# A change to a kernel

A Trainium2 kernel in raw Bass. Each change is traced through the code before it is run; then its result is given, and at the end why.

## The inputs

From the reference program:

~~~python
kernel_name = 'mk_seq_postln_d1_jaxref_r4_6c9aba'
~~~

The reference program's inputs, by name, type and shape:

~~~text
L0_attn_x: float32 [1, 4096, 256]
L0_attn_Wq: float32 [256, 256]
L0_attn_bq: float32 [256]
L0_attn_Wk: float32 [256, 64]
L0_attn_bk: float32 [64]
L0_attn_Wv: float32 [256, 64]
L0_attn_bv: float32 [64]
L0_attn_Wo: float32 [256, 256]
L0_attn_bo: float32 [256]
L0_ffn_W_r: float32 [256, 256]
L0_ffn_W_k: float32 [256, 256]
L0_ffn_W_v: float32 [256, 256]
L0_ffn_mu_r: float32 [256]
L0_ffn_mu_k: float32 [256]
~~~

## The kernel

This version passes the check below. Parts that the changes do not touch are left out, as marked.

~~~python
from contextlib import ExitStack
import concourse.bass as bass
from concourse import mybir
F32 = mybir.dt.float32
BF16 = mybir.dt.bfloat16
ALU = mybir.AluOpType
ACT = mybir.ActivationFunctionType
AX_X = mybir.AxisListType.X
P = 128
HEADS = 16
GROUPS = 4
HPG = HEADS // GROUPS
WINDOW = 128
BLK = 128
SUB = 32
NSUB = BLK // SUB
TILE_KEYS = WINDOW + SUB
SB_BLKS = 4
SB = SB_BLKS * BLK
NTILE = GROUPS * NSUB
TPB = 3
NMAXB = -(-NTILE // TPB)
NSCORE = 2 * GROUPS
PARTS = 3
MPARTS = 2
Q_RUNS = (3, 2, 1)
K_PART = (0, 0, 0, 1, 1, 2)
NREP = sum(Q_RUNS)
VCOL = 32
MASKED = -1e30
X_BO = 3
THREE_BANKS = (1, 2, 3)
EPS = 1e-5
def attention_channel_mix(nc, x_nat, x_feat, w_first, w_rest, out):
    S, D = out.shape[1], out.shape[2]
    DH = D // HEADS
    DKV = GROUPS * DH
    DC = D // P
    NBLK = S // BLK
    NSB = S // SB
    QCH = D // P
    NCH = QCH + 1
    ROWS = NREP * DH
    SCALE = float(DH) ** -0.5
    assert 2 * DKV == P and ROWS == 96 and NBLK % SB_BLKS == 0 and NSB % 2 == 0
    N_COLS = NCH + 2 * DC
    MU_COL = NCH
    assert QCH * 2 == HPG and GROUPS * SUB == BLK
    out_blk = out.rearrange("b (t p) d -> (b t) p d", p=BLK)
    q_dram = nc.dram_tensor("q_parts", [2, SB_BLKS, QCH, PARTS, P, BLK], BF16, kind="Internal").ap()
    k_dram = nc.dram_tensor("k_parts", [PARTS, DKV, S], BF16, kind="Internal").ap()
    HEAD = 2
    SPILLS = 16 * PARTS * QCH
    FEWER = SPILLS - 16 * QCH * (SB_BLKS - HEAD)
    K_STACKS = 16 * NREP
    Q_STACKS = 16 * len(Q_RUNS)
    WINDOW_OPS = 4
    MAX_IN = 16 * MPARTS
    with ExitStack() as ctx:
        def sb(name, shape, dt=F32):
            return ctx.enter_context(nc.sbuf_tensor(name, shape, dt))
        def bank(name, dt=F32):
            return ctx.enter_context(nc.psum_tensor(name, [P, 512], dt))
        def sem(name):
            return ctx.enter_context(nc.semaphore(name))
# ... lines 66 to 68 left out
        first_f = sb("first_f", [P, NSUB, TILE_KEYS])
        first_mask = sb("first_mask", [P, NSUB, TILE_KEYS], BF16)
        first = sb("first", [P, N_COLS + DC * NCH * P])
        small_cols = first[:, 0:N_COLS]
# ... lines 73 to 85 left out
        parts = sb("parts", [P, NCH, PARTS, SB], BF16)
        qs = sb("qs", [P, 2, SB_BLKS, HPG, GROUPS, BLK], BF16)
        ks = sb("ks", [P, 2, GROUPS, WINDOW + SB], BF16)
        vals = sb("vals", [P, 2, SB_BLKS, GROUPS, VCOL])
        q_tiles = sb("q_tiles", [P, 2, NTILE, HPG * SUB], BF16)
        windows = sb("windows", [P, 2, GROUPS, NSUB, TILE_KEYS], BF16)
        neg_max = sb("neg_max", [P, NTILE])
        max_parts = sb("max_parts", [P, NTILE, MPARTS], BF16)
        max_rows = sb("max_rows", [P, 2, SUB], BF16)
        probs = sb("probs", [P, 2, NSCORE, HPG * BLK])
        att_t = sb("att_t", [P, HPG * BLK])
# ... lines 97 to 128 left out
        s_masks = sem("s_masks")
        s_zero = sem("s_zero")
        s_idle = sem("s_idle")
        s_first = sem("s_first")
        s_restw = sem("s_restw")
        s_x = [sem("s_x0"), sem("s_x1")]
        s_xbo = sem("s_xbo")
        s_xt = [sem("s_xt0"), sem("s_xt1")]
        s_proj = sem("s_proj")
        s_pcp = sem("s_pcp")
        s_vtr = sem("s_vtr")
        s_val = sem("s_val")
        s_hi = sem("s_hi")
        s_rest = sem("s_rest")
        s_mid = sem("s_mid")
        s_lo = sem("s_lo")
        s_spill_k = sem("s_spill_k")
        s_spill_q = sem("s_spill_q")
        s_stack = sem("s_stack")
        s_stack0 = sem("s_stack0")
        s_tiles = sem("s_tiles")
        h_x = sem("h_x")
        h_proj = sem("h_proj")
        h_hi = sem("h_hi")
        h_pcp = sem("h_pcp")
        h_rest = sem("h_rest")
        h_mid = sem("h_mid")
        h_lo = sem("h_lo")
        h_spill_k = sem("h_spill_k")
        h_spill_q = sem("h_spill_q")
        h_stack_k = sem("h_stack_k")
        h_stack_q = sem("h_stack_q")
        s_ones = sem("s_ones")
        s_stack_k = sem("s_stack_k")
        s_window = sem("s_window")
        s_window_v = sem("s_window_v")
        s_maxsc = sem("s_maxsc")
        s_max = sem("s_max")
        s_mx = sem("s_mx")
        s_maxrow = sem("s_maxrow")
        s_maxin = sem("s_maxin")
        s_score = sem("s_score")
        s_exp = sem("s_exp")
        s_prob = sem("s_prob")
        s_av = sem("s_av")
        s_att_t = sem("s_att_t")
        s_atr = sem("s_atr")
        s_recip = sem("s_recip")
        s_att = sem("s_att")
        s_ctr = sem("s_ctr")
        s_att_c = sem("s_att_c")
        s_wo_ps = sem("s_wo_ps")
        s_y1 = sem("s_y1")
        s_ln1 = sem("s_ln1")
        s_rstd1 = sem("s_rstd1")
        s_shift1 = sem("s_shift1")
        s_x2 = sem("s_x2")
        s_x2tr = sem("s_x2tr")
        s_x2t = sem("s_x2t")
        s_x2p = sem("s_x2p")
        s_diff = sem("s_diff")
        s_mix = sem("s_mix")
        s_r = sem("s_r")
        s_k = sem("s_k")
        s_tanh = sem("s_tanh")
        s_relu = sem("s_relu")
# ... lines 195 to 203 left out
        def later(t, n):
            return not isinstance(t, int) or t >= n
        def at(j, par, d):
            return (j + d) % SB_BLKS, par ^ ((j + d) // SB_BLKS & 1)
        head = slice(0, HEAD * BLK)
        def cols(s):
            return slice(HEAD * BLK if s == 0 else 0, SB)
        def sliding(par, j, g, n):
            src = ks[0:ROWS, par, g:g + n, j * BLK:j * BLK + TILE_KEYS]
            (lanes, rows), (g_step, _), (k_step, _) = src.ap
            return bass.AP(src.tensor, src.offset,
                           [[lanes, rows], [g_step, n], [k_step * SUB, NSUB], [k_step, TILE_KEYS]])
        def head_bank(m):
            return (gen0, gen1, av_ps)[m]
        def loaded(s, par):
            return s * 8 + 16 - 8 * par
        def scored(t, i):
            if isinstance(t, int) and t == 0:
                return i // 2 + 1
            return t * NSCORE - NSCORE // 2 + i + 1
        def max_bank(t, j, i):
            if j in THREE_BANKS and later(t, 2):
                return (max_ps[0], max_ps[1], proj_ps)[i % 3]
            return max_ps[i % 2]
        LAST = NBLK - 1
        FIN = NBLK - 4
        def value_bank(u):
            return proj_ps if u == LAST else av_ps
        def r_bank(u):
            return max_ps[1] if u >= FIN else gen0
        def k_bank(u):
            return max_ps[0] if u >= FIN else gen0
        block = ctx.enter_context(nc.Block())
        def run(eng, start, step, finish):
            def superblock(s, par, left=2):
                for j in range(SB_BLKS if left else SB_BLKS - 1):
                    step(s, j, par, project=left > 0, coming=left > 1, maxima=left > 0 or j < SB_BLKS - 1,
                         scores=True)
            start()
            superblock(0, 0)
            for s in range(1, NSB - 3):
                superblock(s, s % 2)
            for left in (2, 1, 0):
                superblock(NSB - 1 - left, (NSB - 1 - left) % 2, left)
            finish()
        def behind(t, j, scores, n):
            return later(t, n) and (scores or j - n < SB_BLKS)
        @block.sync
        def _(sp):
            def load_x(s, par):
                if later(s, 2):
                    sp.wait_ge(s_proj, (s - 1) * NCH)
                    sp.nop(nofuse=True)
                sp.dma_start(x_t[:, par, :, cols(s)], x_feat[s][:, :, cols(s)]).then_inc(s_xt[par], 16)
            def load_rows(s, par):
                if later(s, 2):
                    sp.wait_ge(s_xbo, (s - 1) * SB_BLKS)
                    sp.nop(nofuse=True)
                sp.dma_start(x_in[:, par], x_nat[s]).then_inc(s_x[par], 16)
            def spill_q(s, par, m):
                sp.wait_ge(s_lo, s * NCH + m + 2)
                sp.nop(nofuse=True)
                if s == 0:
                    for j in range(HEAD, SB_BLKS):
                        sp.dma_start(q_dram[0, j, m].rearrange("a p t -> p a t"),
                                     parts[:, 1 + m, :, j * BLK:(j + 1) * BLK]).then_inc(s_spill_q, 16)
                else:
                    for a in range(PARTS):
                        sp.dma_start(q_dram[par, :, m, a].rearrange("j p t -> p j t"),
                                     parts[:, 1 + m, a, :].rearrange("p (j t) -> p j t", t=BLK)).then_inc(s_spill_q, 16)
            def spill_k(s):
                sp.wait_ge(s_lo, s * NCH + 1)
                sp.nop(nofuse=True)
                c = cols(s)
                sp.dma_start(k_dram[:, :, bass.ds(s * SB + c.start, SB - c.start)].rearrange("a p t -> p a t"),
                             parts[0:DKV, 0, :, c]).then_inc(s_spill_k, 16)
            def stack_k(s, par):
                sp.wait_ge(s_spill_k, s * 16 + 16)
                if later(s, 2):
                    sp.wait_ge(s_score, scored(s * SB_BLKS - SB_BLKS - 1, NSCORE - 1))
                sp.nop(nofuse=True)
                for r in range(NREP):
                    src = k_dram[K_PART[r]].rearrange("(g d) t -> d g t", d=DH)
                    if not later(s, 1):
                        sp.dma_start(ks[r * DH:(r + 1) * DH, par, :, WINDOW + HEAD * BLK:], src[:, :, HEAD * BLK:SB]).then_inc(s_stack_k, 16)
                    else:
                        sp.dma_start(ks[r * DH:(r + 1) * DH, par],
                                     src[:, :, bass.ds(s * SB - WINDOW, WINDOW + SB)]).then_inc(s_stack_k, 16)
            def stack_q(s, par, blocks, done):
                sp.wait_ge(s_spill_q, s * SPILLS + SPILLS - FEWER)
                if later(s, 2):
                    sp.wait_ge(s_score, scored(s * SB_BLKS - SB_BLKS - 1, NSCORE - 1))
                for i, n in enumerate(Q_RUNS):
                    row = sum(Q_RUNS[:i]) * DH
                    sp.dma_start(qs[row:row + n * DH, par, blocks].rearrange("r j (m x) g t -> r (j m) (x g t)", m=QCH),
                                 q_dram[par, blocks, :, 0:n].rearrange("j m a (d y) t -> (a d) (j m) (y t)", d=DH)
                                 ).then_inc(done, 16)
            def head_spill_k():
                sp.wait_ge(h_lo, 1)
                sp.nop(nofuse=True)
                sp.dma_start(k_dram[:, :, head].rearrange("a p t -> p a t"), parts[0:DKV, 0, :, head]).then_inc(h_spill_k, 16)
            def head_spill_q(m):
                sp.wait_ge(h_lo, m + 2)
                sp.nop(nofuse=True)
                for j in range(HEAD):
                    sp.dma_start(q_dram[0, j, m].rearrange("a p t -> p a t"),
                                 parts[:, 1 + m, :, j * BLK:(j + 1) * BLK]).then_inc(h_spill_q, 16)
            def head_stack_k():
                sp.wait_ge(h_spill_k, 16)
                sp.nop(nofuse=True)
                for r in range(NREP // 2):
                    sp.dma_start(ks[r * DH:(r + 1) * DH, 0, :, WINDOW:WINDOW + HEAD * BLK],
                                 k_dram[K_PART[r], :, head].rearrange("(g d) t -> d g t", d=DH)).then_inc(h_stack_k, 16)
            def max_in(t, j, par):
                sp.wait_ge(s_maxrow, t + 1)
                sp.nop(nofuse=True)
                for a in range(MPARTS):
                    sp.dma_start(qs[ROWS + a:ROWS + a + 1, par, j].rearrange("a h g t -> a (h g t)"),
                                 max_rows[a::MPARTS, j % 2]).then_inc(s_maxin, 16)
            def store(t, buf):
                sp.wait_ge(s_out, t + 1)
                sp.nop(nofuse=True)
                sp.dma_start(out_blk[t], out_t[:, buf]).then_inc(s_store[buf], 16)
            def load_head():
                sp.dma_start(x_t[:, 0, :, head], x_feat[0][:, :, head]).then_inc(h_x, 16)
            def start():
                load_head()
                load_x(0, 0)
                load_x(1, 1)
                sp.dma_start(rest_w[:, :], w_rest).then_inc(s_restw, 16)
                head_spill_k()
                head_spill_q(0)
                head_spill_q(1)
                head_stack_k()
                spill_k(0)
                spill_q(0, 0, 0)
                spill_q(0, 0, 1)
                stack_k(0, 0)
                max_in(0, 0, 0)
                stack_q(0, 0, slice(HEAD, SB_BLKS), s_stack)
                spill_k(1)
            def step(s, j, par, project, coming, maxima, scores):
                t = s * SB_BLKS + j
                if j == 3 and s + 3 < NSB:
                    load_x(s + 3, 1 - par)
                ahead = project and later(s, 1)
                if ahead and j == 0:
                    spill_k(s + 1)
                    spill_q(s + 1, 1 - par, 0)
                    stack_k(s + 1, 1 - par)
                if maxima:
                    max_in(t + 1, *at(j, par, 1))
                if ahead and j == 0:
                    spill_q(s + 1, 1 - par, 1)
                if s == 0 and j == 0:
                    stack_k(1, 1)
                    spill_q(1, 1, 0)
                if s == 0 and j == 1:
                    spill_q(1, 1, 1)
                if project and j == 2:
                    stack_q(s + 1, 1 - par, slice(1, SB_BLKS), s_stack)
                if project and j == 1:
                    stack_q(s + 1, 1 - par, slice(0, 1), s_stack0)
                if coming and j == 3:
                    load_rows(s + 2, par)
                if project and j == 1:
                    if s == 0:
                        load_x(2, 0)
                        load_rows(1, 1)
                if behind(t, j, scores, 5):
                    store(t - 5, (j - 5) % 2)
            def finish():
                for u in range(LAST - 5, NBLK):
                    store(u, u % 2)
                for buf in range(2):
                    sp.wait_ge(s_store[buf], 16 * (NBLK // 2) + 1)
                    sp.nop(nofuse=True)
            run(sp, start, step, finish)
        @block.gpsimd
        def _(pool):
            def x_plus_bo(u):
                s, par, j = u // SB_BLKS, u // SB_BLKS % 2, u % SB_BLKS
                if u >= X_BO:
                    pool.wait_ge(s_y1, u - X_BO + 1)
                if u == 0:
                    pool.wait_ge(s_restw, 16)
                if j == 0:
                    pool.wait_ge(s_x[par], loaded(s, par))
                nc.gpsimd.tensor_tensor(x_bo[:, u % X_BO], x_in[:, par, j], bo_b, ALU.add).then_inc(s_xbo, 1)
            def low_part(s, m):
                pool.wait_ge(s_mid, s * NCH + m + 1)
                c = cols(s)
                nc.gpsimd.tensor_tensor(parts[:, m, 2, c], rest[:, m, c], parts[:, m, 1, c], ALU.subtract).then_inc(s_lo, 1)
            def head_low(m):
                pool.wait_ge(h_mid, m + 1)
                nc.gpsimd.tensor_tensor(parts[:, m, 2, head], rest[:, m, head], parts[:, m, 1, head], ALU.subtract).then_inc(h_lo, 1)
            def mask(t, i, buf):
                pool.wait_ge(s_exp, scored(t, i))
                pool.nop(nofuse=True)
                v = probs[:, buf, i].rearrange("p (h q) -> p h q", q=BLK)
                sign = 1 if i % 2 else -1
                nc.gpsimd.affine_select(out=v, in_=v, compare_op=ALU.is_ge if i % 2 else ALU.is_gt, fill=0.0,
                                        base=0, pattern=[[0, HPG], [sign, BLK]],
                                        channel_multiplier=-sign).then_inc(s_prob, 1)
            def rstd(u, var, mv, out_, shift, ready, done, shifted):
                pool.wait_ge(ready, u * 3 + 3)
                nc.gpsimd.tensor_tensor(out_[:, :], var[:, :], minus_half[:, :], ALU.pow).then_inc(done, 1)
                pool.wait_ge(done, u + 1)
                nc.gpsimd.tensor_scalar(shift[:, :], mv[:, 0:1], out_[:, 0:1], -1.0, ALU.mult,
                                        ALU.mult).then_inc(shifted, 1)
            def first_rstd(u):
                rstd(u, var1, mv1, rstd1, shift1, s_ln1, s_rstd1, s_shift1)
            def second_rstd(u):
                b = u % 2
                rstd(u, var2[b], mv2[b], rstd2[b], shift2[b], s_ln2, s_rstd2, s_shift2)
            def difference(u):
                pool.wait_ge(s_x2t, u + 1)
                if u:
                    pool.wait_ge(s_mix, u * 4)
                if u and u % SB_BLKS == 0:
                    pool.wait_ge(s_x2p, u // SB_BLKS)
                k0 = u % SB_BLKS * BLK
                nc.gpsimd.tensor_tensor(diff[:, :, :], x2_t[:, :, k0 + 1:k0 + 1 + BLK], x2_t[:, :, k0:k0 + BLK],
                                        ALU.subtract).then_inc(s_diff, 1)
            def constants():
# ... lines 429 to 434 left out
                pool.wait_ge(s_ident, 1)
                nc.gpsimd.affine_select(out=edge_f[ROWS:P, 0], in_=edge_f[ROWS:P, 0], compare_op=ALU.is_gt, fill=MASKED,
                                        base=0, pattern=[[1, SUB]], channel_multiplier=-1).then_inc(s_const, 1)
                nc.gpsimd.affine_select(out=edge_f[ROWS:P, 1], in_=edge_f[ROWS:P, 1], compare_op=ALU.is_ge, fill=MASKED,
                                        base=0, pattern=[[-1, SUB]], channel_multiplier=1).then_inc(s_const, 1)
                pool.wait_ge(s_const, 5)
                nc.gpsimd.memset(first_f[:, :, :], 0.0).then_inc(s_const, 1)
                pool.wait_ge(s_const, 6)
                nc.gpsimd.affine_select(out=first_f[:, :, :], in_=first_f[:, :, :], compare_op=ALU.is_ge, fill=MASKED,
                                        base=-WINDOW, pattern=[[SUB, NSUB], [1, TILE_KEYS]],
                                        channel_multiplier=0).then_inc(s_const, 1)
            def ones(par):
                if par:
                    pool.wait_ge(s_lo, NCH)
                else:
                    pool.wait_ge(h_lo, NCH)
                nc.gpsimd.memset(ks[ROWS:P, par], 1.0).then_inc(s_ones, 1)
                pool.wait_ge(s_ones, par + 1)
            def start():
                constants()
                head_low(0)
                head_low(1)
                head_low(2)
                ones(0)
                low_part(0, 0)
                low_part(0, 1)
                low_part(0, 2)
                ones(1)
                low_part(1, 0)
            def step(s, j, par, project, coming, maxima, scores):
                t = s * SB_BLKS + j
                ahead = project and later(s, 1)
# ... lines 467 to 526 left out
        def _(act):
            def high_part(s, m, ps=None):
                act.wait_ge(s_proj, s * NCH + m + 1)
                if later(s, 1):
                    if m:
                        act.wait_ge(s_spill_q, s * SPILLS - FEWER)
                        if s == 1:
                            act.wait_ge(h_spill_q, 16 * QCH * HEAD)
                    else:
                        act.wait_ge(s_spill_k, s * 16)
                        if s == 1:
                            act.wait_ge(h_spill_k, 16)
                c = cols(s)
                nc.scalar.activation(parts[:, m, 0, c], (ps or proj_ps)[:, c], ACT.Identity,
                                     bias=small_cols[:, m:m + 1]).then_inc(s_hi, 1)
                if m == 0:
                    if later(s, 1):
                        act.wait_ge(s_vtr, s)
                    nc.scalar.activation(kv_proj[:, c], (ps or proj_ps)[:, c], ACT.Identity,
                                         bias=small_cols[:, 0:1]).then_inc(s_pcp, 1)
            def middle_part(s, m):
                act.wait_ge(s_rest, s * NCH + m + 1)
                c = cols(s)
                nc.scalar.copy(parts[:, m, 1, c], rest[:, m, c]).then_inc(s_mid, 1)
            def head_high(m):
                if m == 0:
                    act.wait_ge(s_first, 16)
                act.wait_ge(h_proj, m + 1)
                nc.scalar.activation(parts[:, m, 0, head], head_bank(m)[:, head], ACT.Identity,
                                     bias=small_cols[:, m:m + 1]).then_inc(h_hi, 1)
                if m == 0:
                    nc.scalar.activation(kv_proj[:, head], head_bank(m)[:, head], ACT.Identity,
                                         bias=small_cols[:, 0:1]).then_inc(h_pcp, 1)
            def head_middle(m):
                act.wait_ge(h_rest, m + 1)
                nc.scalar.copy(parts[:, m, 1, head], rest[:, m, head]).then_inc(h_mid, 1)
            def exps(t, i, buf):
                act.wait_ge(s_score, scored(t, i))
                if i <= 1 and later(t, 2):
                    act.wait_ge(s_av, t - 1)
                nc.scalar.activation(probs[:, buf, i], score_ps[i % 2][:, :], ACT.Exp, scale=SCALE).then_inc(s_exp, 1)
            def window_copy(t, s, j, par, half):
                if half == 0:
                    if t == 0:
                        act.wait_ge(s_zero, 1)
                        act.wait_ge(h_stack_k, K_STACKS)
                    elif t == HEAD or j == 0:
                        act.wait_ge(s_stack_k, s * K_STACKS + K_STACKS)
                    if later(t, 2):
                        act.wait_ge(s_maxsc, (t - 1) * NMAXB)
                g, n = GROUPS // WINDOW_OPS * half, GROUPS // WINDOW_OPS
                nc.scalar.copy(windows[0:ROWS, j % 2, g:g + n], sliding(par, j, g, n)).then_inc(s_window, 1)
            def att_t_copy(u):
                act.wait_ge(s_av, u + 1)
                nc.scalar.copy(att_t[:, :], value_bank(u)[:, :]).then_inc(s_att_t, 1)
            def att_c_copy(u):
                act.wait_ge(s_ctr, u + 1)
                nc.scalar.copy(att_c[:, :, :],
                               value_bank(u)[:, 0:D].rearrange("p (c q) -> p c q", q=BLK)).then_inc(s_att_c, 1)
            def first_norm(u):
                act.wait_ge(s_shift1, u + 1)
                if u >= 3:
                    act.wait_ge(s_x2tr, u - 2)
                    act.wait_ge(s_y2, u - 2)
                nc.scalar.activation(x2[:, u % 3], y1[:, :], ACT.Identity, bias=shift1[:, 0:1],
                                     scale=rstd1[:, 0:1]).then_inc(s_x2, 1)
            def x2_t_copy(u):
                act.wait_ge(s_x2tr, u + 1)
                if u >= SB_BLKS:
                    act.wait_ge(s_mix, (u - 2) * 4)
                k0 = 1 + u % SB_BLKS * BLK
                nc.scalar.copy(x2_t[:, :, k0:k0 + BLK],
                               gen1[:, 0:DC * BLK].rearrange("p (c q) -> p c q", q=BLK)).then_inc(s_x2t, 1)
            def tanh(u):
                act.wait_ge(s_r, u + 1)
                if u >= FIN:
                    act.wait_ge(s_gated, u)
                nc.scalar.activation(tanh_r[:, :], r_bank(u)[:, 0:D], ACT.Tanh, scale=0.5).then_inc(s_tanh, 1)
            def relu(u):
                act.wait_ge(s_k, u + 1)
                nc.scalar.activation(relu_k[:, :, :], k_bank(u)[:, 0:DC * BLK].rearrange("p (c q) -> p c q", q=BLK),
                                     ACT.Relu).then_inc(s_relu, 1)
            def square(u):
                act.wait_ge(s_relu, u + 1)
                nc.scalar.activation(act_k[:, :, :], relu_k[:, :, :], ACT.Square).then_inc(s_act_k, 1)
            def second_norm(u):
                act.wait_ge(s_shift2, u + 1)
                if u >= 2:
                    act.wait_ge(s_store[u % 2], 16 * (u // 2) + 1)
                nc.scalar.activation(out_t[:, u % 2], y2[u % 2][:, :], ACT.Identity, bias=shift2[u % 2][:, 0:1],
                                     scale=rstd2[u % 2][:, 0:1]).then_inc(s_out, 1)
            def head_stack_k():
                act.wait_ge(h_spill_k, 16)
                for r in range(NREP // 2, NREP):
                    act.dma_start(ks[r * DH:(r + 1) * DH, 0, :, WINDOW:WINDOW + HEAD * BLK],
                                  k_dram[K_PART[r], :, head].rearrange("(g d) t -> d g t", d=DH)).then_inc(h_stack_k, 16)
            def head_stack_q():
                act.wait_ge(h_spill_q, 16 * QCH * HEAD)
                for i, n in enumerate(Q_RUNS):
                    row = sum(Q_RUNS[:i]) * DH
                    act.dma_start(qs[row:row + n * DH, 0, 0:HEAD].rearrange("r j (m x) g t -> r (j m) (x g t)", m=QCH),
                                  q_dram[0, 0:HEAD, :, 0:n].rearrange("j m a (d y) t -> (a d) (j m) (y t)", d=DH)
                                  ).then_inc(h_stack_q, 16)
            def first_rows():
                act.dma_start(x_in[:, 0], x_nat[0]).then_inc(s_x[0], 16)
            def loads():
                act.dma_start(first[:, :], w_first).then_inc(s_first, 16)
                act.wait_ge(s_const, 1)
                nc.scalar.activation(warm[:, :], minus_half[:, :], ACT.Exp)
            def start():
                loads()
                head_high(0)
                head_high(1)
                head_middle(0)
                head_high(2)
                head_middle(1)
                head_middle(2)
                high_part(0, 0, proj_ps)
                high_part(0, 1, max_ps[0])
                middle_part(0, 0)
                head_stack_k()
                head_stack_q()
                high_part(0, 2, max_ps[1])
                middle_part(0, 1)
                middle_part(0, 2)
                window_copy(0, 0, 0, 0, 0)
                window_copy(0, 0, 0, 0, 1)
                high_part(1, 0, gen0)
                high_part(1, 1, gen1)
                window_copy(1, 0, 1, 0, 0)
                window_copy(1, 0, 1, 0, 1)
                first_rows()
                middle_part(1, 0)
            def step(s, j, par, project, coming, maxima, scores):
                t = s * SB_BLKS + j
                ahead = project and later(s, 1)
                f1, f2, f3, f5 = (behind(t, j, scores, n) for n in (1, 2, 3, 5))
                more = maxima and (project or j < SB_BLKS - 2)
                s2 = s if j < SB_BLKS - 2 else s + 1
                j2, p2 = at(j, par, 2)
                if ahead and j == 0:
                    middle_part(s + 1, 1)
                if more:
                    window_copy(t + 2, s2, j2, p2, 0)
                if coming and j == 3:
                    high_part(s + 2, 0)
                if scores and t:
                    exps(t, 0, j % 2)
                if scores:
                    exps(t, 1, j % 2)
                if scores and t:
                    exps(t, 2, j % 2)
                if scores:
                    exps(t, 3, j % 2)
                if more:
                    window_copy(t + 2, s2, j2, p2, 1)
                    window_copy(t + 2, s2, j2, p2, 2)
                if f1:
                    att_t_copy(t - 1)
                if f2:
                    first_norm(t - 2)
                if scores and t:
                    exps(t, 4, j % 2)
                if f3:
                    tanh(t - 3)
                if scores:
                    exps(t, 5, j % 2)
                if coming and j == 3:
                    middle_part(s + 2, 0)
                if more:
                    window_copy(t + 2, s2, j2, p2, 3)
                if f5:
                    second_norm(t - 5)
                if ahead and j == 0:
                    high_part(s + 1, 2)
                if scores and t:
                    exps(t, 6, j % 2)
                if coming and j == 3:
                    high_part(s + 2, 1)
                if f3:
                    relu(t - 3)
                    square(t - 3)
                if scores:
                    exps(t, 7, j % 2)
                if f2:
                    x2_t_copy(t - 2)
                if ahead and j == 0:
                    middle_part(s + 1, 2)
                if f1:
                    att_c_copy(t - 1)
                if s == 0 and j == 0:
                    high_part(1, 2, av_ps)
                    middle_part(1, 1)
                    middle_part(1, 2)
            def finish():
                exps(LAST, 0, LAST % 2)
                exps(LAST, 1, LAST % 2)
                first_norm(LAST - 2)
                exps(LAST, 2, LAST % 2)
                att_t_copy(LAST - 1)
                exps(LAST, 3, LAST % 2)
# ... lines 728 to 759 left out
        def _(dve):
            def rest_part(s, m, ps=None):
                dve.wait_ge(s_hi, s * NCH + m + 1)
                if m == 0:
                    dve.wait_ge(s_pcp, s + 1)
                if later(s, 1):
                    dve.wait_ge(s_lo, s * NCH - NCH + m + 1)
                c = cols(s)
                nc.vector.scalar_tensor_tensor(out=rest[:, m, c], in0=(ps or proj_ps)[:, c],
                                               scalar=small_cols[:, m:m + 1], in1=parts[:, m, 0, c],
                                               op0=ALU.add, op1=ALU.subtract).then_inc(s_rest, 1)
            def head_rest(m):
                dve.wait_ge(h_hi, m + 1)
                if m == 0:
                    dve.wait_ge(h_pcp, 1)
                nc.vector.scalar_tensor_tensor(out=rest[:, m, head], in0=head_bank(m)[:, head],
                                               scalar=small_cols[:, m:m + 1], in1=parts[:, m, 0, head],
                                               op0=ALU.add, op1=ALU.subtract).then_inc(h_rest, 1)
            def val_copy(s, par):
                dve.wait_ge(s_vtr, s + 1)
                if later(s, 2):
                    dve.wait_ge(s_av, s * SB_BLKS - 3)
                nc.vector.tensor_copy(vals[:, par, :, :, 0:DH],
                                      proj_ps[:, 0:SB].rearrange("p (j x g d) -> p j x g d", x=2, g=GROUPS, d=DH)[:, :, 1]
                                      ).then_inc(s_val, 1)
            def tile_q(t, s, j, par):
                if t == 0:
                    dve.wait_ge(h_stack_q, Q_STACKS)
                elif j == 0:
                    dve.wait_ge(s_stack0, s * Q_STACKS)
                elif j == (HEAD if s == 0 else 1):
                    dve.wait_ge(s_stack, s * Q_STACKS + Q_STACKS)
                nc.vector.tensor_copy(q_tiles[0:ROWS, j % 2].rearrange("r n (h q) -> r n h q", q=SUB),
                                      qs[0:ROWS, par, j].rearrange("r h g (n q) -> r (g n) h q", q=SUB)
                                      ).then_inc(s_tiles, 1)
            def tile_max(t, j, i):
                n = min(TPB, NTILE - TPB * i)
                dve.wait_ge(s_maxsc, t * NMAXB + i + 1)
                nc.vector.tensor_reduce(neg_max[:, TPB * i:TPB * i + n],
                                        max_bank(t, j, i)[:, 0:n * TILE_KEYS].rearrange("p (n k) -> p n k", k=TILE_KEYS),
                                        AX_X, ALU.max, negate=True).then_inc(s_max, 1)
            def turn_max(t, j):
                dve.wait_ge(s_max, t * NMAXB + NMAXB)
                nc.vector.tensor_copy(max_parts[:, :, 0], neg_max[:, :]).then_inc(s_mx, 1)
                dve.wait_ge(s_mx, t * 2 + 1)
                nc.vector.tensor_tensor(max_parts[:, :, 1], neg_max[:, :], max_parts[:, :, 0], ALU.subtract).then_inc(s_mx, 1)
                dve.wait_ge(s_mx, t * 2 + 2)
                if later(t, 2):
                    dve.wait_ge(s_maxin, t * MAX_IN - MAX_IN)
                nc.vector.transpose(max_rows[:, j % 2], max_parts[:, :, :].rearrange("p n a -> p (n a)")).then_inc(s_maxrow, 1)
            def moments(u, y, y_done, stats, mv, var, done):
                dve.wait_ge(y_done, u + 1)
                nc.vector.bn_stats(stats[:, :], y[:, :]).then_inc(done, 1)
                dve.wait_ge(done, u * 3 + 1)
                dve.nop(nofuse=True)
                nc.vector.bn_aggr(mv[:, :], stats[:, :]).then_inc(done, 1)
                dve.wait_ge(done, u * 3 + 2)
                nc.vector.tensor_scalar(var[:, :], mv[:, 1:2], EPS, None, ALU.add).then_inc(done, 1)
            def token_before(u):
                if u and u % SB_BLKS == 0:
                    dve.wait_ge(s_x2t, u)
                    nc.vector.tensor_copy(x2_t[:, :, 0:1], x2_t[:, :, SB:SB + 1]).then_inc(s_x2p, 1)
            def mixed(u, w):
                dve.wait_ge(s_diff, u + 1)
                if u:
                    dve.wait_ge(s_k if w else s_r, u)
                k0 = u % SB_BLKS * BLK
                for c in range(DC):
                    nc.vector.scalar_tensor_tensor(
                        out=mix[:, w, c], in0=diff[:, c],
                        scalar=small_cols[:, MU_COL + w * DC + c:MU_COL + w * DC + c + 1],
                        in1=x2_t[:, c, k0:k0 + BLK], op0=ALU.mult, op1=ALU.add).then_inc(s_mix, 1)
            def gate(u):
                dve.wait_ge(s_v, u + 1)
                dve.wait_ge(s_tanh, u + 1)
                nc.vector.scalar_tensor_tensor(out=gated[:, :], in0=tanh_r[:, :], scalar=1.0,
                                               in1=gen0[:, 0:D], op0=ALU.add, op1=ALU.mult).then_inc(s_gated, 1)
            def second_residual(u):
                dve.wait_ge(s_gated, u + 1)
                dve.wait_ge(s_x2, u + 1)
                if u >= 2:
                    dve.wait_ge(s_out, u - 1)
                nc.vector.scalar_tensor_tensor(out=y2[u % 2][:, :], in0=gated[:, :], scalar=0.5,
                                               in1=x2[:, u % 3], op0=ALU.mult, op1=ALU.add).then_inc(s_y2, 1)
                moments(u, y2[u % 2], s_y2, stats2, mv2[u % 2], var2[u % 2], s_ln2)
            def normalise(u):
                dve.wait_ge(s_atr, u + 1)
                acc = value_bank(u)[:, :].rearrange("p (h g v) -> p h g v", h=HPG, v=VCOL)
                rc = recip[:, :].rearrange("p (h g v) -> p h g v", h=HPG, v=1)
                nc.vector.reciprocal(rc, acc[:, :, :, DH:DH + 1]).then_inc(s_recip, 1)
                dve.wait_ge(s_recip, u + 1)
                if u:
                    dve.wait_ge(s_ctr, u)
                nc.vector.tensor_tensor(att[:, :].rearrange("p (g h v) -> p h g v", g=GROUPS, v=DH),
                                        acc[:, :, :, 0:DH], rc.to_broadcast([P, HPG, GROUPS, DH]),
                                        ALU.mult).then_inc(s_att, 1)
            def first_residual(u):
                dve.wait_ge(s_wo_ps, u + 1)
                dve.wait_ge(s_xbo, u + 1)
                if u:
                    dve.wait_ge(s_x2, u)
                nc.vector.tensor_tensor(y1[:, :], gen1[:, 0:D], x_bo[:, u % X_BO],
                                        ALU.add).then_inc(s_y1, 1)
                moments(u, y1, s_y1, stats1, mv1, var1, s_ln1)
            def constants():
                nc.vector.memset(idle_rows[:, :], 0.0).then_inc(s_idle, 1)
                nc.vector.memset(windows[ROWS:P].rearrange("r b g n k -> r (b g n) k")[:, :, SUB:WINDOW], 0.0).then_inc(s_masks, 1)
                nc.vector.memset(ks[0:ROWS, 0, :, 0:WINDOW], 0.0).then_inc(s_zero, 1)
                dve.wait_ge(s_ident, 1)
                nc.vector.tensor_copy(ident_b[:, :], ident[:, :]).then_inc(s_masks, 1)
# ... lines 870 to 879 left out
            def fills():
                nc.vector.memset(vals[:, :, :, :, DH:DH + 1], 1.0).then_inc(s_zero, 1)
                nc.vector.memset(vals[:, :, :, :, DH + 1:], 0.0).then_inc(s_zero, 1)
                nc.vector.memset(x2_t[:, :, 0:1], 0.0).then_inc(s_zero, 1)
                for buf in range(2):
                    nc.vector.memset(out_t[:, buf, 0:1], 0.0).then_inc(s_store[buf], 1)
            def mask_copy():
                dve.wait_ge(s_const, 7)
                nc.vector.tensor_copy(first_mask[:, :, :], first_f[:, :, :]).then_inc(s_masks, 1)
            def window_half(t):
                dve.wait_ge(h_stack_k, K_STACKS)
                g = GROUPS // 2
                nc.vector.tensor_copy(windows[0:ROWS, t, g:], sliding(0, t, g, GROUPS - g)).then_inc(s_window_v, 1)
            def start():
                constants()
# ... lines 895 to 914 left out
                rest_part(1, 0, gen0)
            def step(s, j, par, project, coming, maxima, scores):
                t = s * SB_BLKS + j
                ahead = project and later(s, 1)
# ... lines 919 to 984 left out
            run(dve, start, step, finish)
        @block.tensor
        def _(pe):
            def head_chunk(m):
                if m == 0:
                    pe.wait_ge(s_first, 16)
                    pe.wait_ge(h_x, 16)
                for c in range(DC):
                    ins = nc.tensor.matmul(head_bank(m)[:, head], wqkv[:, c, m * P:(m + 1) * P], x_t[:, 0, c, head],
                                           start=(c == 0), stop=(c == DC - 1))
                ins.then_inc(h_proj, 1)
            def project_chunk(s, m, par, ps=None):
                if m == 0:
# ... lines 998 to 1000 left out
                    if later(s, 2):
                        pe.wait_ge(s_max, (s - 1) * SB_BLKS * NMAXB)
                elif ps is None:
                    pe.wait_ge(s_rest, s * NCH + m)
                    if m == 1:
                        pe.wait_ge(s_pcp, s + 1)
                    if m == 2 and later(s, 2):
                        pe.wait_ge(s_max, ((s - 1) * SB_BLKS + 2) * NMAXB)
                if s == 1:
                    pe.wait_ge(h_rest, m + 1)
                q = cols(s)
                for c in range(DC):
                    ins = nc.tensor.matmul((ps or proj_ps)[:, q], wqkv[:, c, m * P:(m + 1) * P], x_t[:, par, c, q],
                                           start=(c == 0), stop=(c == DC - 1))
                ins.then_inc(s_proj, 1)
            def v_turn(s):
                pe.wait_ge(s_pcp, s + 1)
                if s == 0:
                    pe.wait_ge(s_ident, 1)
                    pe.wait_ge(h_pcp, 1)
                if s == 1:
                    pe.wait_ge(s_val, 1)
                else:
                    pe.wait_ge(s_rest, s * NCH + (NCH if later(s, 1) else 1))
                if later(s, 2):
                    pe.wait_ge(s_max, ((s - 1) * SB_BLKS + 3) * NMAXB)
                for b in range(SB_BLKS):
                    ins = nc.tensor.transpose(proj_ps[:, b * BLK:(b + 1) * BLK],
                                              kv_proj[:, b * BLK:(b + 1) * BLK], ident[:, :])
                ins.then_inc(s_vtr, 1)
            def max_scores(t, j, par, i, s=0, project=False):
                if t == 0 and i == 0:
                    pe.wait_ge(s_zero, 4)
                    pe.wait_ge(s_masks, 9)
                if i == 0:
                    pe.wait_ge(s_tiles, t + 1)
                    if not later(t, 2):
                        pe.wait_ge(s_window, (t + 1) * WINDOW_OPS // 2)
                        pe.wait_ge(s_window_v, t + 1)
                    else:
                        pe.wait_ge(s_window, (t + 1) * WINDOW_OPS - WINDOW_OPS)
                    if later(t, 1):
                        pe.wait_ge(s_max, t * NMAXB - 1)
                elif i == 1:
                    if later(t, 1):
                        pe.wait_ge(s_max, t * NMAXB)
                elif j in THREE_BANKS and later(t, 2):
                    if i == 2:
                        if project and later(s, 1) and j == 1:
                            pe.wait_ge(s_rest, s * NCH + NCH + 2)
                        elif project and later(s, 1) and j == 2:
                            pe.wait_ge(s_rest, s * NCH + 2 * NCH)
                        else:
                            pe.wait_ge(s_val, s + 2 if project else s + 1)
                    elif i > 2:
                        pe.wait_ge(s_max, t * NMAXB + i - 2)
                elif i >= 2:
                    pe.wait_ge(s_max, t * NMAXB + i - 1)
                tiles = range(TPB * i, min(TPB * (i + 1), NTILE))
                out_ps = max_bank(t, j, i)[:, 0:len(tiles) * TILE_KEYS]
                for k, tile in enumerate(tiles):
                    g, n = tile // NSUB, tile % NSUB
                    dst = out_ps[:, k * TILE_KEYS:(k + 1) * TILE_KEYS]
                    if not later(t, 1):
                        nc.tensor.matmul(dst, ident_b[:, :], first_mask[:, n], start=(k == 0), stop=False,
                                         skip_group_check=True)
                    ins = nc.tensor.matmul(dst, q_tiles[:, j % 2, tile], windows[:, j % 2, g, n],
                                           start=(k == 0 and later(t, 1)), stop=(k == len(tiles) - 1), skip_group_check=True)
                ins.then_inc(s_maxsc, 1)
            def score(t, j, par, i):
                g = i // 2
                if t == 0 and i == 1:
                    pe.wait_ge(s_ones, 2)
                if i == 0 or (i == 1 and not later(t, 1)):
                    pe.wait_ge(s_maxin, t * MAX_IN + MAX_IN)
                if later(t, 1):
                    pe.wait_ge(s_exp, scored(t, i) - 2)
                elif i > 1:
                    pe.wait_ge(s_exp, scored(t, i) - 1)
                k0 = j * BLK + (WINDOW if i % 2 else 0)
                nc.tensor.matmul(score_ps[i % 2][:, :].rearrange("p (h q) -> p h q", q=BLK),
                                 ks[0:ROWS + MPARTS, par, g, k0:k0 + BLK], qs[0:ROWS + MPARTS, par, j, :, g, :],
                                 start=True, stop=True).then_inc(s_score, 1)
            def values(t, j, par, half):
                if t == LAST:
                    pe.wait_ge(s_prob, scored(t, NSCORE - 2 + half))
                elif half == 0:
                    pe.wait_ge(s_prob, scored(t, NSCORE - 1))
                    if later(t, 1):
                        pe.wait_ge(s_att_c, t)
                if t == 0:
                    pe.wait_ge(s_rest, 2 * NCH)
                jk, pk = at(j, par, half - 1)
                if half or later(t, 1):
                    for g in range(GROUPS):
                        ins = nc.tensor.matmul(value_bank(t)[g * VCOL:(g + 1) * VCOL, :], vals[:, pk, jk, g, :],
                                               probs[:, j % 2, 2 * g + half], start=(half == 0 or not later(t, 1)),
                                               stop=(half == 1), skip_group_check=True)
                if half:
                    ins.then_inc(s_av, 1)
            def keep_running(out_ps, n):
                pe.wait_ge(s_idle, 1)
                for _ in range(n):
                    nc.tensor.matmul(out_ps[:, :], idle_rows[:, 0:P], idle_rows[:, :], start=True, stop=True)
            def second_product(u):
                pe.wait_ge(s_act_k, u + 1)
                if u >= FIN:
                    pe.wait_ge(s_gated, u)
                for c in range(DC):
                    ins = nc.tensor.matmul(gen0[:, 0:D], act_k[:, c], w_t[:, 2, c], start=(c == 0),
                                           stop=(c == DC - 1))
                ins.then_inc(s_v, 1)
            def turn_x2(u):
                pe.wait_ge(s_x2, u + 1)
                for c in range(DC):
                    ins = nc.tensor.transpose(gen1[:, c * BLK:(c + 1) * BLK], x2[:, u % 3, c * P:(c + 1) * P],
                                              ident[:, :])
                ins.then_inc(s_x2tr, 1)
            def turn_back(u):
                pe.wait_ge(s_att_t, u + 1)
                for h in range(HPG):
                    ins = nc.tensor.transpose(value_bank(u)[:, h * P:(h + 1) * P], att_t[:, h * BLK:(h + 1) * BLK],
                                              ident[:, :])
                ins.then_inc(s_atr, 1)
            def turn_attention(u):
                pe.wait_ge(s_att, u + 1)
                for c in range(DC):
                    ins = nc.tensor.transpose(value_bank(u)[:, c * BLK:(c + 1) * BLK], att[:, c * P:(c + 1) * P],
                                              ident[:, :])
                ins.then_inc(s_ctr, 1)
            def r_product(u):
                if u >= FIN:
                    pe.wait_ge(s_mix, u * 4 + 4)
                    pe.wait_ge(s_max, NBLK * NMAXB)
                    pe.wait_ge(s_tanh, u)
                else:
# ... lines 1137 to 1143 left out
            def k_product(u):
                if u >= FIN:
                    pe.wait_ge(s_mix, u * 4 + 2)
                    pe.wait_ge(s_max, NBLK * NMAXB)
                    pe.wait_ge(s_relu, u)
                else:
# ... lines 1150 to 1156 left out
            def output_product(u):
                if u == 0:
                    pe.wait_ge(s_restw, 16)
                pe.wait_ge(s_att_c, u + 1)
                if u:
                    pe.wait_ge(s_x2t, u)
                for c in range(DC):
                    ins = nc.tensor.matmul(gen1[:, 0:D], att_c[:, c], wo[:, c], start=(c == 0),
                                           stop=(c == DC - 1))
                ins.then_inc(s_wo_ps, 1)
            def start():
# ... lines 1168 to 1185 left out
                v_turn(1)
            def step(s, j, par, project, coming, maxima, scores):
                t = s * SB_BLKS + j
                ahead = project and later(s, 1)
# ... lines 1190 to 1283 left out
def _columns(a, n):
    return a.reshape(n, P).T
def kernel(**inputs):
# ... lines 1287 to 1289 left out
    def given(name):
        return np.asarray(inputs[name])
    x = given("L0_attn_x")
    B, S, D = x.shape
    DH = D // HEADS
    NSB, DC = B * S // SB, D // P
    x_nat = x.reshape(NSB, SB_BLKS, P, D).transpose(0, 2, 1, 3)
    x_feat = x.reshape(NSB, SB, DC, P).transpose(0, 3, 2, 1)
    def by_lane(a):
        return a.reshape(a.shape[:-1] + (GROUPS, 2, 2, DH)).swapaxes(-4, -3).swapaxes(-3, -1).reshape(a.shape)
# ... lines 1300 to 1310 left out
    for name, a in (("x_nat", x_nat), ("x_feat", x_feat), ("w_first", w_first), ("w_rest", w_rest)):
        arrays[name] = np.ascontiguousarray(a)
        args.append(nc.dram_tensor(name, a.shape, mybir.dt.from_np(a.dtype), kind="ExternalInput").ap())
    args.append(nc.dram_tensor("out_0", x.shape, F32, kind="ExternalOutput").ap())
# ... lines 1315 to 1318 left out
~~~

## The check

Each version is built for the chip and then run in the instruction-level simulator with its race detector on. The run must end, and the outputs must be finite and agree with the reference within bounds. A version can fail by a data race, a semaphore race, a deadlock, NaN or inf, wrong values, a read of memory that it has not written, or a refusal by the build. The simulator fills memory that was never written with NaN and refuses most reads of bytes that still belong to an earlier tile.

## Change 1, to the kernel above

~~~diff
--- before.py
+++ after.py
@@ -161,6 +161,7 @@
         s_ones = sem("s_ones")
         s_stack_k = sem("s_stack_k")
         s_window = sem("s_window")
+        s_window_d = sem("s_window_d")
         s_window_v = sem("s_window_v")
         s_maxsc = sem("s_maxsc")
         s_max = sem("s_max")
@@ -320,6 +321,17 @@
                 for a in range(MPARTS):
                     sp.dma_start(qs[ROWS + a:ROWS + a + 1, par, j].rearrange("a h g t -> a (h g t)"),
                                  max_rows[a::MPARTS, j % 2]).then_inc(s_maxin, 16)
+            def window_load(t, s, j, par):
+                if t == HEAD or j == 0:
+                    sp.wait_ge(s_stack_k, s * K_STACKS + K_STACKS)
+                sp.wait_ge(s_maxsc, (t - 1) * NMAXB)
+                sp.nop(nofuse=True)
+                for g in range(GROUPS):
+                    src = ks[0:ROWS, par, g, j * BLK:j * BLK + TILE_KEYS]
+                    (lanes, rows), (k_step, _) = src.ap
+                    sp.dma_start(windows[0:ROWS, j % 2, g],
+                                 bass.AP(src.tensor, src.offset, [[lanes, rows], [k_step * SUB, NSUB], [k_step, TILE_KEYS]])
+                                 ).then_inc(s_window_d, 16)
             def store(t, buf):
                 sp.wait_ge(s_out, t + 1)
                 sp.nop(nofuse=True)
@@ -347,6 +359,8 @@
                 if j == 3 and s + 3 < NSB:
                     load_x(s + 3, 1 - par)
                 ahead = project and later(s, 1)
+                if maxima and (project or j < SB_BLKS - 2):
+                    window_load(t + 2, s if j < SB_BLKS - 2 else s + 1, *at(j, par, 2))
                 if ahead and j == 0:
                     spill_k(s + 1)
                     spill_q(s + 1, 1 - par, 0)
@@ -566,14 +580,9 @@
                     act.wait_ge(s_av, t - 1)
                 nc.scalar.activation(probs[:, buf, i], score_ps[i % 2][:, :], ACT.Exp, scale=SCALE).then_inc(s_exp, 1)
             def window_copy(t, s, j, par, half):
-                if half == 0:
-                    if t == 0:
-                        act.wait_ge(s_zero, 1)
-                        act.wait_ge(h_stack_k, K_STACKS)
-                    elif t == HEAD or j == 0:
-                        act.wait_ge(s_stack_k, s * K_STACKS + K_STACKS)
-                    if later(t, 2):
-                        act.wait_ge(s_maxsc, (t - 1) * NMAXB)
+                if half == 0 and t == 0:
+                    act.wait_ge(s_zero, 1)
+                    act.wait_ge(h_stack_k, K_STACKS)
                 g, n = GROUPS // WINDOW_OPS * half, GROUPS // WINDOW_OPS
                 nc.scalar.copy(windows[0:ROWS, j % 2, g:g + n], sliding(par, j, g, n)).then_inc(s_window, 1)
             def att_t_copy(u):
@@ -661,13 +670,8 @@
                 t = s * SB_BLKS + j
                 ahead = project and later(s, 1)
                 f1, f2, f3, f5 = (behind(t, j, scores, n) for n in (1, 2, 3, 5))
-                more = maxima and (project or j < SB_BLKS - 2)
-                s2 = s if j < SB_BLKS - 2 else s + 1
-                j2, p2 = at(j, par, 2)
                 if ahead and j == 0:
                     middle_part(s + 1, 1)
-                if more:
-                    window_copy(t + 2, s2, j2, p2, 0)
                 if coming and j == 3:
                     high_part(s + 2, 0)
                 if scores and t:
@@ -678,9 +682,6 @@
                     exps(t, 2, j % 2)
                 if scores:
                     exps(t, 3, j % 2)
-                if more:
-                    window_copy(t + 2, s2, j2, p2, 1)
-                    window_copy(t + 2, s2, j2, p2, 2)
                 if f1:
                     att_t_copy(t - 1)
                 if f2:
@@ -693,8 +694,6 @@
                     exps(t, 5, j % 2)
                 if coming and j == 3:
                     middle_part(s + 2, 0)
-                if more:
-                    window_copy(t + 2, s2, j2, p2, 3)
                 if f5:
                     second_norm(t - 5)
                 if ahead and j == 0:
@@ -1038,7 +1037,7 @@
                         pe.wait_ge(s_window, (t + 1) * WINDOW_OPS // 2)
                         pe.wait_ge(s_window_v, t + 1)
                     else:
-                        pe.wait_ge(s_window, (t + 1) * WINDOW_OPS - WINDOW_OPS)
+                        pe.wait_ge(s_window_d, (t - 1) * 16 * GROUPS)
                     if later(t, 1):
                         pe.wait_ge(s_max, t * NMAXB - 1)
                 elif i == 1:
~~~

### Trace

1. Diff in order.
- New semaphore `s_window_d`.
- SP gains `window_load(t, s, j, par)`: four DMAs from `ks[0:ROWS, par, g, ...]` into `windows[0:ROWS, j % 2, g]`, 16 increments each.
- The SP step calls it for block t+2, ahead of `spill_k`, `stack_k` and `max_in`.
- ACT's `window_copy` keeps only the waits for t = 0. Its `s_stack_k` and `s_maxsc` waits go.
- The ACT step loses all four quarter copies and `more`, `s2`, `j2`, `p2`.
- PE `max_scores` for t >= 2 waits `s_window_d` >= `(t - 1) * 16 * GROUPS` instead of `s_window`.

2. Operand shapes. `ks` is [128, 2, 4, 640] bf16, from `WINDOW + SB` = 640. Integer indices for par and g leave two dims, which matches the unpacking `(lanes, rows), (k_step, _)`. The source is [96 lanes], [step 32, count 4], [step 1, count 160]. The destination slice is [96, 4, 160]. For j = 3 the source starts at 384 and its last element is 384 + 96 + 159 = 639, inside the row. Later dims stay in the partition, the dtype is equal, and both sides are SBUF. Source rows overlap, which the Trainium skill's DMA page allows for a source; the destination names each element once. The queue is SP, so the plain copy is legal. Each lane gives four 320-byte runs, far below the descriptor limit. No buffer is added.

3. Call indices. At step t = 0, j = 0 the call is `window_load(2, 0, 2, 0)`. At step 2 (j = 2) it is `window_load(4, 1, 0, 1)`, since `at(2, 0, 2)` gives (0, 1). In the last superblock, `project` is false and j = 0, 1 load its blocks 2 and 3, so LAST is the final load. Each block from 2 to LAST is loaded once. Blocks 0 and 1 keep ACT copies: `s_window` reaches 2 and 4, matching `(t + 1) * WINDOW_OPS // 2`, and `s_window_v` is unchanged.

4. Counts. One block adds 4 * 16 = 64. PE waits 64 for t = 2, 128 for t = 3, 640 for t = 11. Block t is the (t-1)th load, so the totals are reachable and no wait is short or unreachable.

5. Is `ks` filled before the read? For t = 2 SP waits `s_stack_k` >= 96, the six DMAs of `stack_k(0, 0)`. The columns 256 to 383 come from the head stacks counted by `h_stack_k`. SP does not wait for that semaphore with 96 here, but it waits `s_maxsc` >= 6. That needs `max_scores(0)`, which waited `s_window` >= 2, whose copies followed `act.wait_ge(h_stack_k, K_STACKS)`. Closed. For t = 4 SP waits 192 at step 2, and `stack_k(1, 1)` was issued by SP in step 0. For t = 8 it waits 288 at step 6, with `stack_k(2, 0)` issued at step 4.

6. Do later reads of `ks` lose the ordering that the removed ACT waits gave? `score` reads `ks` behind `s_maxin`, which follows `s_maxrow`, the reductions and `max_scores`. That last now waits on `s_window_d`, whose DMAs follow SP's `s_stack_k` wait. The chain survives by another route.

7. Write after read on `windows`. `window_load(t)` writes slot t % 2 after `s_maxsc` >= (t-1)*6, which is blocks 0 to t-2 finished (NMAXB = ceil(16/3) = 6). For t = 2 this is 6, for t = 5 it is 24. The previous user of the slot is block t-2, so this closes. It also places the earlier write of the slot before the new one, since block t-2 waited for its load or copies.

8. Write after read on `ks`. `stack_k(s, par)` for s = 2 waits `scored(3, 7)`. Score 3 follows the maximum of block 3, and PE waited for that block's window load. The DMA's read is finished before the overwrite.

9. Could SP block itself? In step t, `window_load(t + 2)` wants maximum scores through block t. The preceding `max_in(t)` already waited `s_maxrow` >= t+1, hence those scores. The `s_stack_k` waits concern DMAs issued earlier on SP. Nothing `window_load` waits for is issued behind it, so no cycle appears in printed lines.

10. Neighbours left on ACT. `exps` waits `s_score` and `s_av`; `att_t_copy` waits `s_av`; `high_part` waits `s_spill_k`, `s_spill_q`, `s_vtr`; `x2_t_copy` waits `s_mix`. Each names its own producer, and none rests on the removed `s_maxsc` wait in the printed text.

11. Can the PE wait be met by other increments? The first pair is load 2 and load 3. Step 0: SP issues load 2 (increments up to 64), then `max_in(1)` waits `s_maxrow` >= 2. That depends on `max_scores(1)`, which reads windows slot 1, not load 2. Then `stack_k(1, 1)` waits `s_spill_k` and `spill_q` waits `s_lo`; no printed line waits `s_window_d` on SP. Step 1: load 3 waits `s_maxsc` >= 12, blocks 0 and 1 only, so it may be issued with load 2 still in flight. PE's wait for block 2 is `s_window_d` >= 64, and it stands after `max_scores(1)`.

12. Numbers: load 2 may have landed 56 of its 64 increments, and load 3's DMAs may have delivered 8. The total is 64 and PE reads slot 0 while part of load 2 is missing. The Trainium skill's DMA page says that completion is not FIFO per issuing engine and that two DMAs in flight sharing one semaphore can fill each other's count; one semaphore per in-flight slot is needed. Sharing the SP queue therefore gives no order.

13. Does a middle trip close it? At step 9, load 11 waits `s_maxsc` >= 60, blocks 0 to 9. Block 9 waited for load 9 (count 512). Load 10 was issued at step 8 and is consumed only by `max_scores(10)`, whose threshold is 576. Load 11 takes the counter from 576 to 640. `max_in(9)` does not depend on load 10. For loads whose target j is 0, the extra wait is on `s_stack_k`, again not on load t-1. At the last pair, load LAST-1 and load LAST stand the same way.

14. Could PE's wait always have passed before load 3 is issued? The order of calls in the PE step is partly left out. It does not matter: load 3 is released by the last increment of `max_scores(1)`, and the block 2 wait is a later instruction on PE, with no edge from it to SP. Contrast `s_stack` and `s_stack0`, split so that block 0's wait does not share a counter with the DMAs that follow, and `s_store`, `s_x`, `s_xt`, split by buffer.

15. Weighing. Shapes, counts, slot reuse, `ks` ordering and progress all close. What stays open is `s_window_d`: two blocks' DMAs share it and the first one's wait is unordered with the second's increments, likely on every trip from block 2 onward. Stale windows would be its consequence on some schedules. The forecast is a semaphore race, met first at PE's wait for 64 or the like.

Verdict before the run: it fails with a semaphore race (chance of passing: 10 in 100).

### Result

The version failed with a semaphore race.

~~~text
SemaphoreRace: SP (I-128) increments semaphore 139:s_window_d from 64 to 80 and is not ordered after PE (I-5558)'s wait for it >= 64, which can be met by SP (I-105) (incremented it to 16), SP (I-106) (incremented it to 32), SP (I-107) (incremented it to 48), SP (I-108) (incremented it to 64) and also by SP (I-106) (incremented it to 32), SP (I-107) (incremented it to 48), SP (I-108) (incremented it to 64) and this update: on hardware the wait may pass after either.
~~~

## Trying a fix

Steps 11 to 14 of the trace found it. SP I-105 to I-108 are load 2, I-128 is load 3's first DMA, and PE I-5558 is block 2's wait for 64 on `s_window_d`. The repair must give each `windows` slot its own semaphore and count.

~~~diff
--- before.py
+++ after.py
@@ -162,5 +162,5 @@
         s_stack_k = sem("s_stack_k")
         s_window = sem("s_window")
-        s_window_d = sem("s_window_d")
+        s_window_d = [sem("s_window_d0"), sem("s_window_d1")]
         s_window_v = sem("s_window_v")
         s_maxsc = sem("s_maxsc")
@@ -332,5 +332,5 @@
                     sp.dma_start(windows[0:ROWS, j % 2, g],
                                  bass.AP(src.tensor, src.offset, [[lanes, rows], [k_step * SUB, NSUB], [k_step, TILE_KEYS]])
-                                 ).then_inc(s_window_d, 16)
+                                 ).then_inc(s_window_d[j % 2], 16)
             def store(t, buf):
                 sp.wait_ge(s_out, t + 1)
@@ -1038,5 +1038,5 @@
                         pe.wait_ge(s_window_v, t + 1)
                     else:
-                        pe.wait_ge(s_window_d, (t - 1) * 16 * GROUPS)
+                        pe.wait_ge(s_window_d[j % 2], (t - j % 2) * 8 * GROUPS)
                     if later(t, 1):
                         pe.wait_ge(s_max, t * NMAXB - 1)
~~~

Load t+2 waits `s_maxsc` >= (t+1)*6, so its increments follow PE's wait for load t on the same semaphore. The counts are 64 for blocks 2 and 3, 128 for 4 and 5, each reachable. One more semaphore is used. The remaining risk is an ordering that the removed ACT waits gave to left-out lines and that the first fault hid; the printed chains close, so passing is likely. Chance of passing: 88 in 100.

The patched version passed the check.

The pass confirms that two semaphores with per-slot counts cure the race and that no further fault shows in the simulator; the patched version was not run on a chip. The change and the overlap of neighbouring loads stay. "must give each `windows` slot its own semaphore" is too strong: SP waiting for load t-1's full count before issuing load t would also order the increments, at the cost of that overlap.

## Why change 1 failed

The rule comes from the message and the Trainium skill's DMA page: one in-flight DMA group's completion may not be read from a counter that another in flight also raises and that the wait does not count, unless the later increments are ordered after the wait or after the increments that it counts. Before the change these windows were ACT copies, strict FIFO with an increment on each copy. A chip would be exposed too: the DMA page reports stale partitions under this pattern. No run here shows wrong output from this kernel.

The trace in hindsight. The forecast was right, and steps 11 and 12 decided it. Three closings and one sentence of step 13 assume a sound wait. Step 4's "no wait is short": the totals are right, but 64 can be met with load 2 incomplete. Step 7's reason for "places the earlier write of the slot before the new one" fails for load 4, because block 2's wait is the racy one. Step 8's "PE waited for that block's window load" assumes that block 3's wait for 128 is sound. Step 13's "Block 9 waited for load 9 (count 512)" fails as step 4's sentence does, because load 10, released at `s_maxsc` >= 54, can fill that count. Step 15's "Shapes, counts, slot reuse, `ks` ordering and progress all close" repeats the closings of steps 4, 7 and 8 and is no sounder than they are. Step 13 lists too little between loads 10 and 11: `store(3)`, the spills and `stack_k(3, 1)` stand there, and `spill_q(3, 1, 1)` waits `s_lo` >= 12, which follows `exps(8, 7)`. The message names only the pair of loads 2 and 3. Step 15's "on every trip" is too wide: before load 4 SP waits for the full count of `spill_q(1, 1, 1)`, issued behind load 3 on the same 16 engines. That other later pairs race, as the remark on step 13 takes it, rests on the left-out PE order. Step 14's "It does not matter" is too quick: before load 3, SP's `spill_q(1, 1, 0)` also waits `s_lo` >= 5, which needs ACT's `middle_part(1, 1)`, issued after `exps(0, 7)` and so after block 0's last score. The left-out PE order therefore did matter, and it is the message that shows PE's wait for block 2 is not ordered before load 3. The patched version's pass supports steps 9 and 10 in the simulator, including the left-out lines.

To carry over. When engine copies become DMAs issued ahead of their consumer, check that the next DMA counting on the same semaphore that the consumer's wait does not count is issued only after that wait, or only after the full count of the previous ones has arrived. If neither holds, give each in-flight slot its own semaphore and check the same there, and do not reuse that wait to close buffer-reuse questions.
